# A change to a kernel

A Trainium2 kernel in Tile. Each change is traced through the code before it is run; then its result is given, and at the end why.

## The inputs

From the reference program:

~~~python
kernel_name = 'mk_sandwich_d2_jaxref_r8_4a3301'
~~~

The reference program's inputs, by name, type and shape:

~~~text
L0_attn_x: float32 [2, 1024, 128]
L0_attn_Wq: float32 [512, 128]
L0_attn_Wk: float32 [512, 128]
L0_attn_Wv: float32 [1024, 128]
L0_ffn_gate_w: float32 [8, 128]
L0_ffn_w1: float32 [8, 128, 128]
L0_ffn_b1: float32 [8, 128]
L0_ffn_w2: float32 [8, 128, 128]
L0_ffn_b2: float32 [8, 128]
L0_ffn_w3: float32 [8, 128, 128]
L0_ffn_b3: float32 [8, 128]
L0_ffn_sw1: float32 [256, 128]
L0_ffn_sw2: float32 [256, 128]
L0_ffn_sw3: float32 [128, 256]
L1_attn_Wq: float32 [128, 128]
L1_attn_bq: float32 [128]
L1_attn_Wk: float32 [128, 128]
L1_attn_bk: float32 [128]
L1_attn_Wv: float32 [128, 128]
L1_attn_bv: float32 [128]
L1_attn_Wo: float32 [128, 128]
L1_attn_bo: float32 [128]
L1_ffn_wqkv: float32 [2, 128, 1536]
L1_ffn_q_scale: float32 [2, 64]
L1_ffn_k_scale: float32 [2, 64]
L1_ffn_wo: float32 [2, 512, 128]
L1_ffn_ln_g: float32 [2, 128]
L1_ffn_ln_b: float32 [2, 128]
L1_ffn_w1: float32 [2, 128, 682]
L1_ffn_b1: float32 [2, 682]
L1_ffn_w2: float32 [2, 341, 128]
L1_ffn_b2: float32 [2, 128]
~~~

## The kernel

This version passes the check below. Parts that the changes do not touch are left out, as marked.

~~~python
from contextlib import ExitStack
from itertools import chain
import numpy as np
import concourse.bass as bass
import concourse.tile as tile
from concourse import mybir
from concourse._compat import with_exitstack
F32 = mybir.dt.float32
F32R = mybir.dt.float32r
F16 = mybir.dt.float16
BF16 = mybir.dt.bfloat16
I32 = mybir.dt.int32
# ... lines 13 to 15 left out
PSUM = bass.MemoryType.PSUM
ENGINES = [getattr(mybir.EngineType, n) for n in ("PE", "DVE", "Activation", "Pool")]
B, N, D = 2, 1024, 128
NT = N // 128
# ... lines 20 to 23 left out
class Core:
    def __init__(self, tc, A):
        self.tc, self.nc, self.A = tc, tc.nc, A
        self.last = {}
    def pool(self, name, bufs, side, **kw):
        return self.tc.tile_pool(name=name, bufs=bufs, side=side, reuse_waits="tile", **kw)
    def psum(self, name, bufs):
        return self.tc.tile_pool(name=name, bufs=bufs, space=PSUM, reuse_waits="tile")
    def f(self, ap):
        return ap.bitcast(F32)
    def mm3(self, out, lh, ll, rh, rl, start=True, stop=True, **kw):
        mm = self.nc.tensor.matmul
        mm(out, lh, rh, start=start, stop=False, **kw)
        mm(out, lh, rl, start=False, stop=False, **kw)
        mm(out, ll, rh, start=False, stop=stop, **kw)
# ... lines 39 to 46 left out
        for _ in range(3):
# ... lines 48 to 51 left out
    def exp_tables(self, after=None):
# ... lines 53 to 56 left out
    def ln_stats(self, pool, src, T=NT, newton=False):
        nc = self.nc
        st = pool.tile([128, T, 6], F32, name="ln_st")
        mv = pool.tile([128, T, 2], F32, name="ln_mv")
        for t in range(T):
            nc.vector.bn_stats(st[:, t, :], src(t))
            nc.vector.bn_aggr(mv[:, t, :], st[:, t, :])
        rs = pool.tile([128, T], F32, name="ln_rs")
        nc.vector.tensor_scalar(rs, mv[:, :, 1], EPS, None, ALU.add)
        if newton:
            return mv, self.rsqrt(pool, rs, T, EPS)
        rstd = pool.tile([128, T], F32, name="ln_rstd")
        nc.gpsimd.tensor_tensor(rstd, rs, self.nhalf[:, :T], ALU.pow)
        return mv, rstd
# ... lines 71 to 77 left out
    def ln_tokens(self, pool, src, name):
        mv, rstd = self.ln_stats(pool, lambda t: src[:, t, :])
        xn = pool.tile([128, NT, D], F32, name=name)
# ... lines 81 to 83 left out
    def ln_to(self, pool, dst, src, mv, rstd, scalar=False):
        if scalar:
            T = len(dst)
            nb = pool.tile([128, T], F32, name="ln_nb")
            self.nc.vector.scalar_tensor_tensor(nb, mv[:, :T, 0], -1.0, rstd[:, :T], ALU.mult, ALU.mult)
        for t, y in enumerate(dst):
            if scalar:
                self.nc.scalar.activation(y, src(t), AF.Identity, scale=rstd[:, t : t + 1], bias=nb[:, t : t + 1])
            else:
                self.ln_apply(y, src(t), mv, rstd, t)
# ... lines 94 to 98 left out
    def queue(self, f, *args):
        traced = self.nc.cur_bb.bb.instructions
        start = len(traced)
        r = self.behind(f, *args)
        for i in traced[start:]:
            if i.engine in ENGINES:
                self.last[i.engine] = i
        return r
    def add_ln_steps(self, pool, X, src, T, t0):
        mv, rstd = self.ln_stats(pool, src, T)
        yield
        y = pool.tile([128, T, D], F32, name="ln_y")
        self.ln_to(pool, [y[:, t, :] for t in range(T)], src, mv, rstd, True)
        yield
        self.nc.vector.tensor_tensor(X[:, t0 : t0 + T, :], X[:, t0 : t0 + T, :], y, ALU.add)
    def add_ln(self, pool, X, src, T=NT, t0=0, y=None, scalar=False):
        nc = self.nc
        mv, rstd = self.ln_stats(pool, src, T)
        if y is None:
            y = pool.tile([128, T, D], F32, name="ln_y")
        self.ln_to(pool, [y[:, t, :] for t in range(T)], src, mv, rstd, scalar)
        nc.vector.tensor_tensor(X[:, t0 : t0 + T, :], X[:, t0 : t0 + T, :], y, ALU.add)
    def split_r(self, hi, lo, src):
        a = self.nc.scalar.copy(hi, src)
        return a, self.nc.vector.tensor_tensor(lo, src, self.f(hi) if hi.dtype == F32R else hi, ALU.subtract)
    def transposed(self, ps_pool, xn, c):
        ps = ps_pool.tile([128, 512], F32, name="sm")
        for i in range(4):
            self.nc.tensor.transpose(ps[:, 128 * i : 128 * i + 128], xn[:, 4 * c + i, :], self.ident)
        return ps
    def split_T(self, pool, ps_pool, xn, name):
        h = pool.tile([128, N], F32R, name=name + "h")
        l = pool.tile([128, N], F32R, name=name + "l")
        for c in range(2):
            ps = self.transposed(ps_pool, xn, c)
            s = slice(512 * c, 512 * c + 512)
            self.split_r(h[:, s], l[:, s], ps)
        return h, l
def phase1(k, X):
    nc, A = k.nc, k.A
    H, R = 8, 64
    QSCALE = 16.0
    MSCALE = 64.0
    with ExitStack() as es:
        pool = lambda name, bufs: es.enter_context(k.pool(name, bufs, "left"))
        wp = pool("p1w", 1)
        xp = pool("p1x", 1)
# ... lines 146 to 151 left out
        ps_sm = k.ps_sm
        big = lambda: ps_big.tile([128, 2, 512], F32, name="big")
        flat = lambda ps: ps.rearrange("p a n -> p (a n)")
        w = tp.tile([128, 2, 512], F32, name="w")
        nc.sync.dma_start(w, A["t_wqk"])
        wqh = tp.tile([128, 2, 512], F16, name="wqh")
        wql = tp.tile([128, 2, 512], F16, name="wql")
        wv = tp.tile([128, H, D], F32, name="wv")
        wvh = wp.tile([128, H, D], F16, name="wvh")
        wvl = wp.tile([128, H, D], F16, name="wvl")
        V = [[wp.tile([128, NT, 2, D + 1], F16, name=f"V{i}{n}") for n in "hl"] for i in range(2)]
        mz = [wp.tile([128, 4, 128], F16, name=f"mz{i}") for i in range(2)]
        ones = wp.tile([128, 128], F16, name="ones")
        def scaled(hi, lo, src, scale):
            a = nc.scalar.activation(hi, src, AF.Copy, scale=scale)
            return a, nc.vector.scalar_tensor_tensor(lo, src, scale, hi, ALU.mult, ALU.subtract)
        S = {}
        def tokens(b):
            xn = tp.tile([128, NT, D], F32, name="xn")
            xTh, xTl = x2.tile([128, N], F16, name="xTh"), x2.tile([128, N], F16, name="xTl")
            for c in range(2):
                src = X[:, NT * b + 4 * c : NT * b + 4 * c + 4, :]
                mv, rstd = k.ln_stats(x2, lambda t: src[:, t, :], 4, False)
                yield
                k.ln_to(x2, [xn[:, 4 * c + t, :] for t in range(4)], lambda t: src[:, t, :], mv, rstd, scalar=b == 1)
                s = slice(512 * c, 512 * c + 512)
                yield
                hi, _ = k.split_r(xTh[:, s], xTl[:, s], k.transposed(ps_sm, xn, c))
                S["first"] = S.get("first", hi)
            S["x", b] = xTh, xTl
        def project(pair, which):
            b, a = pair // 4, pair % 4
            xTh, xTl = S["x", b]
            ps = big()
            ws = slice(128 * a, 128 * a + 128)
            for c in range(2):
                s = slice(512 * c, 512 * c + 512)
                k.mm3(ps[:, c, :], wqh[:, which, ws], wql[:, which, ws], xTh[:, s], xTl[:, s])
            n = "qk"[which]
            hi, lo = qp.tile([128, N], F16, name=n + "h"), qp.tile([128, N], F16, name=n + "l")
            S[n, pair] = hi, lo
            scaled(hi, lo, flat(ps), QSCALE / VSCALE)
        def values_of(pair, c):
            b, a = pair // 4, pair % 4
            xTh, xTl = S["x", b]
            vh, vl = V[pair % 2]
            ps = big().rearrange("p a (t n) -> p (a t) n", t=2)
            hs = slice(2 * a, 2 * a + 2)
            for i in range(4):
                ts = slice(512 * c + 128 * i, 512 * c + 128 * i + 128)
                k.mm3(ps[:, i, :], xTh[:, ts], xTl[:, ts], wvh[:, hs, :], wvl[:, hs, :])
            src = ps.rearrange("p t (e d) -> p t e d", e=2)
            s = slice(4 * c, 4 * c + 4)
            k.split_r(vh[:, s, :, :D], vl[:, s, :, :D], src)
        rows = (slice(0, 64), slice(64, 128))
        def maxima(n):
# ... lines 208 to 210 left out
            ps = big()
            for e, r in enumerate(rows):
# ... lines 213 to 215 left out
            S["red"] = nc.vector.tensor_reduce(S["n", u][:, i // 2, c, :], ps, AX.X, ALU.max, negate=True)
            if i == 7:
                negated(u)
        def negated(u):
            nm = S.pop(("n", u))
            nb = up.tile([128, 4, 2], F32, name="nb")
            nc.vector.tensor_tensor(nb, nm[:, :, 0, :], nm[:, :, 1, :], ALU.min)
            nc.vector.tensor_scalar(mz[u % 2][:, :, 0:128:64], nb, 1.0 / MSCALE, None, ALU.mult)
        def as_rows(u):
            z = mz[u % 2]
            ps = flat(big())[:, :512]
            for i in range(4):
                nc.tensor.matmul(ps[:, 128 * i : 128 * i + 128], z[:, i, :], k.ident16, start=True, stop=True)
            S["m", u] = up.tile([128, 512], F16, name="mrow")
            nc.scalar.copy(S["m", u], ps)
        def scores(n):
            u, j = n // 8, n % 8
            pair, c = u // 2, u % 2
            (qh, ql), (kh, kl), m = S["q", pair], S["k", pair], S["m", u]
            ks, qs = slice(128 * j, 128 * j + 128), slice(512 * c, 512 * c + 512)
            st = big()
            for i, (l, r) in enumerate(((kh, qh), (kh, ql), (kl, qh), (ones, m))):
                for e, d in enumerate(rows):
                    nc.tensor.matmul(
                        st[:, e, :], l[d, :] if i == 3 else l[d, ks], r[d, :] if i == 3 else r[d, qs], start=i == 0, stop=i == 3
                    )
            p = pp.tile([128, 2, 512], F32, name="p", bufs=3)
            S["exp"] = nc.scalar.activation(p, st, AF.Exp, scale=QSCALE**-2)
            hl = pp.tile([128, 2, 2, 512], F16, name="hl", bufs=18)
            nc.scalar.copy(hl[:, 0], p)
            S["lo"] = nc.gpsimd.tensor_tensor(hl[:, 1], p, hl[:, 0], ALU.subtract)
            S["p", n] = hl
        def values(n):
            u, i = n // 8, n % 8
            pair, c, e = u // 2, u % 2, i % 2
            t = 4 * c + i // 2
            vh, vl = V[pair % 2]
            S["u", n] = po = ps_u.tile([128, D + 1], F32, name="pu") if n % 2 else ps_sm.tile([128, D + 1], F32, name="sm")
            ts = slice(128 * (t % 4), 128 * (t % 4) + 128)
            for j in range(NT):
                hl = S["p", 8 * u + j]
                k.mm3(po, hl[:, 0, e, ts], hl[:, 1, e, ts], vh[:, j, e, :], vl[:, j, e, :], start=j == 0, stop=j == NT - 1)
        def accumulate(n):
            u, i = n // 8, n % 8
            pair, c, e = u // 2, u % 2, i % 2
            b, h, t = pair // 4, 2 * (pair % 4) + e, 4 * c + i // 2
            po = S.pop(("u", n))
            ri = up.tile([128, 1], F32, name="ri")
            nc.vector.reciprocal(ri, po[:, D : D + 1])
            acc = k.acc
            if h == 0:
                nc.vector.tensor_scalar(acc[:, t, :], po[:, :D], ri, None, ALU.mult)
            else:
                nc.vector.scalar_tensor_tensor(acc[:, t, :], po[:, :D], ri, acc[:, t, :], ALU.mult, ALU.add)
            if h == H - 1 and i == 7:
                args = X, lambda t: acc[:, 4 * c + t, :], 4, NT * b + 4 * c
# ... lines 272 to 278 stand in the diff
            nc.gpsimd.memset(mz[i], 0.0)
            nc.gpsimd.memset(V[i][0][:, :, :, D : D + 1], VSCALE)
            nc.gpsimd.memset(V[i][1][:, :, :, D : D + 1], 0.0)
        for _ in tokens(0):
            pass
        scaled(wqh, wql, w, VSCALE)
        with k.tc.issue_after(S["first"].ins):
            nc.scalar.dma_start(wv, A["t_wv"])
            k.rest(nc.scalar)
        yield "main"
        ps_big = es.enter_context(k.psum("p1b", 3))
        ps_u = es.enter_context(k.psum("p1u", 1))
        for i in range(2):
            project(0, i)
        done = 0
        ahead = 12
        lag = 9
        for m in range(steps + lag + 1):
            if m == 0:
                while done < 8:
                    k.queue(maxima, done)
                    done += 1
                k.queue(as_rows, 0)
                k.behind(scaled, wvh, wvl, wv, VSCALE)
            if m < steps:
                k.queue(scores, m)
            if m == 100:
                projecting.close()
            while done < min(steps, m + 1 + ahead):
                k.queue(maxima, done)
                done += 1
            if 0 <= m - lag - 1 < steps:
                k.queue(accumulate, m - lag - 1)
            if "finish" in S and m % 2:
                k.queue(next, S["finish"], None)
            if 0 <= m - lag < steps:
                k.queue(values, m - lag)
            if m % 8 == 4 and m + 4 < steps:
                k.queue(as_rows, m // 8 + 1)
            if m % 16 in (1, 3) and m // 16 + 1 < B * H // 2:
                k.queue(project, m // 16 + 1, m % 16 // 2)
            if m == 22:
                more = tokens(1)
            if m in (22, 26, 30, 36, 42):
                k.queue(next, more, None)
            if m in (2, 4):
# ... lines 325 to 378 stand in the diff
            ps = ps_sm.tile([128, NT, E], F32, name="sm")
            for t in range(NT):
                nc.tensor.matmul(ps[:, t, :], xT[:, 128 * t : 128 * t + 128], gwT, start=True, stop=True)
            m = gp.tile([128, NT], F32, name="m")
            nc.vector.tensor_reduce(m, ps, AX.X, ALU.max)
# ... lines 384 to 389 stand in the diff
            nc.vector.tensor_reduce(m, ex, AX.X, ALU.add)
            ri = gp.tile([128, NT], F32, name="ri")
# ... lines 392 to 552 stand in the diff
    with ExitStack() as es:
        pool = lambda name, bufs: es.enter_context(k.pool(name, bufs, "left"))
        cp = pool("p3c", 1)
        xp = pool("p3x", 1)
        ps_sm = k.ps_sm
        work = lambda: xp.tile([128, NT, D], F32, name="work")
        causal = cp.tile([128, 2, 128], BF16, name="causal")
        nc.gpsimd.dma_start(causal, A["c_causal"])
        identb = cp.tile([128, 128], BF16, name="identb")
        nc.vector.tensor_copy(identb, k.ident)
        pick = cp.tile([128, 4], F32, name="pick")
        nc.sync.dma_start(pick, A["c_pick3"])
        bias = cp.tile([96, 2, G], F32, name="bias")
        nc.sync.dma_start(bias, A["t_bqk3"])
        scale = HD**-0.5
        nc.vector.tensor_scalar(bias[:, 0, :], bias[:, 0, :], scale, None, ALU.mult)
        bvo = cp.tile([128, 2, D], F32, name="bvo")
        for i, n in enumerate(("bv", "bo")):
            nc.sync.dma_start(bvo[:, i, :], A["L1_attn_" + n].partition_broadcast(128))
        wqk = {}
        for i, n in enumerate("qk"):
            w = work().rearrange("p t d -> p (t d)")[:, : G * 96].rearrange("p (g m) -> p g m", g=G)
            nc.sync.dma_start(w, A["t_wqk3"][:, i])
            h = cp.tile([128, G, 96], F32R, name=n + "wh")
            l = cp.tile([128, G, 96], F32R, name=n + "wl")
            if n == "q":
                nc.vector.tensor_scalar(w, w, scale, None, ALU.mult)
            k.split_r(h, l, w)
            wqk[n] = h, l
            yield
        wvo = {}
        for n in "vo":
            w = work()[:, 0, :]
            nc.sync.dma_start(w, A["L1_attn_W" + n])
            h = cp.tile([128, D], F32R, name=f"w{n}h")
            l = cp.tile([128, D], F32R, name=f"w{n}l")
            k.split_r(h, l, w)
            wvo[n] = h, l
            yield
        S = {}
        def tokens(b):
            Xb = X[:, NT * b : NT * b + NT, :]
            mv, rstd = k.ln_stats(xp, lambda t: Xb[:, t, :])
            yield
            xn = work()
            xTh = xp.tile([128, N], F32R, name="xTh")
            xTl = xp.tile([128, N], F32R, name="xTl")
            S["x", b] = xTh, xTl
            for c in range(2):
                for t in range(4 * c, 4 * c + 4):
                    k.ln_apply(xn[:, t, :], Xb[:, t, :], mv, rstd, t)
                yield
                ps = k.transposed(ps_sm, xn, c)
                s = slice(512 * c, 512 * c + 512)
                k.split_r(xTh[:, s], xTl[:, s], ps)
                yield
        yield from tokens(0)
        yield "main"
        wp = pool("p3w", 1)
# ... lines 612 to 619 left out
        def bank():
            turn[0] += 1
            other = turn[0] * 3 % 6 < 3 and not turn[1]
            return pz.tile([128, 512], F32, name="bankz") if other else pb.tile([128, 512], F32, name="bank")
        of = (vp, wp)
        V = [of[i].tile([128, NT, 16, HD + 1], F32, name=f"V{i}") for i in range(2)]
        V16 = [of[i].tile([128, NT, 16, 32], F16, name=f"W{i}") for i in range(2)]
        mx = wp.tile([128, G, NT, 32], F16, name="mx")
        nc.sync.dma_start(mx, A["c_mx3"])
        mx2 = wp.tile([128, 2, 4, 4], F16, name="mx2")
        ao = [k.acc, wp.tile([128, NT, D], F32, name="ao")]
# ... lines 631 to 634 left out
        def values_of(b):
            xTh, xTl = S["x", b]
            for c in range(2):
                ps = ps_sm.tile([128, 4, D], F32, name="sm")
                for i in range(4):
                    ts = slice(512 * c + 128 * i, 512 * c + 128 * i + 128)
                    k.mm3(ps[:, i, :], xTh[:, ts], xTl[:, ts], *wvo["v"])
                for i in range(4):
                    hd = lambda ap: ap.rearrange("p (h d) -> p h d", d=HD)
                    nc.vector.tensor_tensor(V[b][:, 4 * c + i, :, 0:HD], hd(ps[:, i, :]), hd(bvo[:, 0, :]), ALU.add)
                v, h = V[b][:, 4 * c : 4 * c + 4, :, 0:HD], V16[b][:, 4 * c : 4 * c + 4]
                nc.scalar.copy(h[:, :, :, 0:HD], v)
                nc.gpsimd.tensor_tensor(h[:, :, :, HD + 1 : 2 * HD + 1], v, h[:, :, :, 0:HD], ALU.subtract)
                yield
        def make(u, n):
            b, g = u // G, u % G
            xTh, xTl = S["x", b]
            wh, wl = wqk[n]
            i = 0 if n == "q" else 1
            stk = qp.tile([128, N], F16, name=n + "st", bufs=3 if n == "q" else 1)
            S["dma"] = nc.sync.dma_start(stk[96:128, :], A["c_rows3"][i, g])
            bc = bias[:, i, g : g + 1]
            lo = slice(32, 64) if n == "q" else slice(64, 96)
            for c in range(2):
                s = slice(512 * c, 512 * c + 512)
                ps = bank()
                k.mm3(ps[:96, :], wh[:, g, :], wl[:, g, :], xTh[:, s], xTl[:, s])
                nc.scalar.activation(stk[:96, s], ps[:96, :], AF.Identity, bias=bc)
                nc.vector.scalar_tensor_tensor(stk[lo, s], ps[lo, :], bc[lo, :], stk[lo, s], ALU.add, ALU.subtract)
            if n == "k":
                kz = qp.tile([128, 4, N], F16, name="kz")
                for a in range(4):
                    if u and a < 2:
                        S["kz"] = nc.gpsimd.tensor_scalar(kz[:, a, :], stk, pick[:, a : a + 1], None, ALU.mult)
                    else:
                        nc.vector.tensor_scalar(kz[:, a, :], stk, pick[:, a : a + 1], None, ALU.mult)
                stk = kz
            S[n, u] = stk
        units = []
        for t in range(NT):
            for e in range(t // 4 + 1):
                m = {1: 4, 2: 2}.get(t + 1 - 4 * e, 1)
                units += [(t, e, a, m) for a in range(0, 4, m)]
        def max_pass(u, i):
            t, e, a0, m = units[i]
# ... lines 680 to 704 left out
        def scores(n):
# ... lines 706 to 720 left out
            hl = None
            if n % 2 == 0:
                hl = pp.tile([128, 2, 4, 512], F16, name="hl", bufs=2)
# ... lines 724 to 726 left out
        def values(n):
# ... lines 728 to 733 left out
            pt, hl, s, w = S.pop(("p", n))
            parts = [(V[b], lambda a: pt[:, a, :w])]
            if hl is not None:
                parts = [(V16[b], lambda a, i=i: hl[:, i, a, :w]) for i in (1, 0)]
# ... lines 738 to 757 left out
            ps = ps_sm.tile([128, 4, 4, 32], F32, name="sm")
# ... lines 759 to 770 left out
        def finish(b, c):
            oh = op.tile([128, 512], F32R, name="oh", bufs=1)
            ol = op.tile([128, 512], F32R, name="ol", bufs=1)
            k.split_r(oh, ol, k.transposed(ps_sm, ao[b], c))
            ps = ps_sm.tile([128, 4, D], F32, name="sm")
            for i in range(4):
                ts = slice(128 * i, 128 * i + 128)
                k.mm3(ps[:, i, :], oh[:, ts], ol[:, ts], *wvo["o"])
            y = op.tile([128, 4, D], F32, name="y")
            nc.vector.tensor_tensor(y, ps, bvo[:, 1, :].unsqueeze(1).to_broadcast([128, 4, D]), ALU.add)
            k.add_ln(op, X, lambda t: y[:, t, :], 4, NT * b + 4 * c, y=y)
# ... lines 782 to 785 left out
        ahead = 12
        for n in "qk":
            make(0, n)
        done = 0
        later = chain(tokens(1), values_of(1))
# ... lines 791 to 814 left out
def phase4(k, X):
    nc, A = k.nc, k.A
    H, HD, HID = 8, 64, 341
    with ExitStack() as es:
        pool = lambda name, bufs: es.enter_context(k.pool(name, bufs, "right"))
        cp = pool("p4c", 1)
        ps_sm = k.ps_sm
# ... lines 822 to 832 left out
        F = [X[:, NT * b : NT * b + NT, :] for b in range(B)]
        def normalize(b):
            nc.sync.dma_start(kept[:, NT * b : NT * b + NT, :], F[b])
            mv, rstd = k.ln_stats(cp, lambda t: F[b][:, t, :])
# ... lines 837 to 842 left out
        def weights(l, own, work):
            def split(pool, name, shape, dt, src, **kw):
                w = work(shape)
                nc.sync.dma_start(w, src)
                if dt == F16:
                    nc.gpsimd.tensor_scalar(w, w, OSCALE, None, ALU.mult)
                h, lo = pool.tile(shape, dt, name=name + "h"), pool.tile(shape, dt, name=name + "l")
                nc.scalar.copy(h, w)
                nc.gpsimd.tensor_tensor(lo, w, k.f(h) if dt == F32R else h, ALU.subtract)
                return h, lo
# ... lines 853 to 865 left out
            w1 = split(own, "w1", [128, 6, D], F32R, A["t_f1"][l])
            yield
            w2 = split(own, "w2", [128, 3, D], F32R, A["t_f2"][l])
# ... lines 869 to 871 left out
        S = {}
# ... lines 873 to 901 left out
        for _ in normalize(1):
# ... lines 903 to 905 left out
        wp = pool("p4w", 1)
        sp = pool("p4s", 2)
        ps = [es.enter_context(k.psum(f"p4{n}", b)) for n, b in zip("xyz", (3, 3, 1))]
# ... lines 909 to 911 left out
            return ps[turn[0] // 3].tile([128, 512], F32, name="b1")
# ... lines 913 to 919 left out
        from_sm = lambda shape, dt: ps_sm.tile(shape, dt, name="sm")
# ... lines 921 to 928 left out
        K = [wp.tile([128, H, 192], F16, name=f"K{i}") for i in range(RK)]
        V = [wp.tile([128, H, HD + 1], F32, name=f"V{i}") for i in range(RV)]
# ... lines 931 to 956 left out
        def stage_a(i):
            l, b, t = where(i)
            wqh, wql, tab = W[l][0], W[l][1], W[l][9]
            hTh, hTl = S["h", l, b, t // 4]
            ts = slice(128 * (t % 4), 128 * (t % 4) + 128)
            rot = ep.tile([128, 2, H, HD], F32, name="rot")
            t2 = ep.tile([128, 2, H, HD], F32, name="t2")
            sq = sq_place
            for j in range(2):
                pj = bank("a")
                js = slice(512 * j, 512 * j + 512)
                k.mm3(pj, hTh[:, ts], hTl[:, ts], wqh[:, js], wql[:, js])
                pv = heads(pj)
                nc.scalar.activation(sq[:, j], pv, AF.Square)
                bc = lambda ap, m: ap.unsqueeze(1).to_broadcast([128, H, m])
                nc.vector.tensor_tensor(rot[:, j], pv, bc(tab[:, 2 * j, t, :], HD), ALU.mult)
                halves = lambda ap: ap.rearrange("p h (e d) -> p h e d", e=2)
                sin = tab[:, 2 * j + 1, t, :].rearrange("p (e d) -> p e d", e=2).unsqueeze(1).to_broadcast([128, H, 2, 32])
                nc.vector.tensor_tensor(halves(t2[:, j]), halves(pv)[:, :, ::-1, :], sin, ALU.mult)
            S["a", i] = rot, t2, sq
# ... lines 977 to 1024 left out
        def stage_b2(i):
# ... lines 1026 to 1028 left out
            ts = slice(128 * (t % 4), 128 * (t % 4) + 128)
# ... lines 1030 to 1041 left out
        def stage_c(i):
            l, b, t = where(i)
            k0 = i % RK
            Q, Qz = S["q", i]
            mk = mask0 if t == 0 else mask
            for g in range(2):
                pg = bank("c").rearrange("p (h n) -> p h n", h=4)
                nc.tensor.matmul(pg, identb, bc4(mk[:, 0, :]), start=True, stop=False)
                for h in range(4 * g, 4 * g + 4):
                    for w in range(2):
                        nc.tensor.matmul(
                            pg[64 * w : 64 * w + 64, h % 4, :],
                            Qz[:, h, 64 * w : 64 * w + 64],
                            K[k0][:, h, 64 * w : 64 * w + 128],
                            start=False,
                            stop=h % 4 == 3,
                            tile_position=(0, 64 * w),
                        )
                nc.vector.tensor_reduce(mz[i % 2][:, 4 * g : 4 * g + 4], pg, AX.X, ALU.max, negate=True)
            S["z", i] = mz[i % 2]
            if t < NT - 1:
                dst = Kc[b] if t == 3 else K[(i + 1) % RK][:, :, 0:64]
                if ENG["kc"] == "a":
                    keep(nc.scalar.activation(dst, K[k0][:, :, 128:192], AF.Copy, scale=fac[:, t : t + 1]))
                else:
                    keep(nc.vector.tensor_scalar(dst, K[k0][:, :, 128:192], fac[:, t : t + 1], None, ALU.mult))
# ... lines 1068 to 1073 left out
        def stage_d(i):
# ... lines 1075 to 1079 left out
            for g in range(2):
                st = bank("d").rearrange("p (h w n) -> p h w n", h=4, w=2)
                nc.tensor.matmul(st, identb, bc4(mk[:, 1, :]), start=True, stop=False)
                for j in range(4):
                    h = 4 * g + j
                    nc.tensor.matmul(st[:, j, :, :], pick[:, h, :], mT, start=False, stop=False)
                    for w in range(2):
                        kw = K[k0][:, h, 64 * w : 64 * w + 128]
# ... lines 1088 to 1129 left out
        def stage_g(l, b, t0, T, last):
# ... lines 1131 to 1135 left out
            def place(name, other):
# ... lines 1137 to 1139 left out
                return sp.tile([128, 512], F32, name=name, bufs=1)
# ... lines 1141 to 1146 left out
            mv, rstd = k.ln_stats(sp, lambda t: hc[:, t, :], T)
# ... lines 1148 to 1185 left out
            yT = place("hc", "sq")[:, :n]
# ... lines 1187 to 1192 left out
            if l == 1:
# ... lines 1194 to 1196 left out
                mv, rstd = k.ln_stats(sp, lambda t: F[b][:, t0 + t, :], T)
# ... lines 1198 to 1215 left out
        while i < 32 + late[-1] or gens:
            if i == 2:
                own = es.enter_context(k.pool("p4v", 1, "right"))
            if i == 12:
                gens.append(weights(1, own, lambda shape: ep.tile(shape, F32, name="t2")))
# ... lines 1221 to 1234 left out
            if 0 <= n < 32:
                l, b, t = where(n)
                if n in ENDS:
                    T = n - ([-1] + ENDS)[ENDS.index(n)]
# ... lines 1239 to 1241 left out
def tile_kernel(ctx: ExitStack, tc: tile.TileContext, A, out, first=1, last=4):
    nc = tc.nc
    k = Core(tc, A)
    const = ctx.enter_context(tc.tile_pool(name="const", bufs=1))
    X = const.tile([128, B * NT, D], F32, name="X")
    tokens = lambda t: A["L0_attn_x"].rearrange("b (t p) d -> p (b t) d", p=128)[:, t, :]
# ... lines 1248 to 1250 left out
    k.ident = const.tile([128, 128], F32, name="ident")
# ... lines 1252 to 1260 left out
    k.tri = const.tile([128, 8, 8], F32, name="tri")
    k.bsel = const.tile([128, 8], F32, name="bsel")
    k.acc = const.tile([128, NT, D], F32, name="acc")
    k.ps_sm = ctx.enter_context(tc.tile_pool(name="ps_sm", bufs=1, space=PSUM))
# ... lines 1265 to 1274 left out
    k.later = []
# ... lines 1276 to 1280 left out
    for i, g in enumerate(gens):
        while not ready[i]:
            prepare(i)
        def tick(*after):
            with ExitStack() as es:
                for ins in after:
                    es.enter_context(tc.issue_after(ins.ins))
                prepare(i + 1)
        k.tick = tick
        for _ in g:
# ... lines 1291 to 1297 left out
def consts():
# ... lines 1299 to 1301 left out
    bsel = np.zeros((128, 8), np.float32)
# ... lines 1303 to 1306 left out
    tri = np.tril(np.ones((8, 8), np.float32), -1)
# ... lines 1308 to 1310 left out
    rows = np.zeros((2, 4, 4, 8, N), np.float16)
# ... lines 1312 to 1370 left out
    w1 = a["L1_ffn_w1"].reshape(2, 128, 2, 341)
# ... lines 1372 to 1394 left out
~~~

## The check

Each version is built for the chip and then run in the instruction-level simulator with its race detector on. The run must end, and the outputs must be finite and agree with the reference within bounds. A version can fail by a data race, a semaphore race, a deadlock, NaN or inf, wrong values, a read of memory that it has not written, or a refusal by the build. The simulator fills memory that was never written with NaN and refuses most reads of bytes that still belong to an earlier tile. Tile gives a tile its slot at its first write; tiles of one tag take their slots in the order in which the code first writes them, while other ready work may be reordered; a deadlock over slots is found when the kernel is built.

## Change 1, to the kernel above

~~~diff
--- before.py
+++ after.py
@@ -272,7 +272,7 @@
                 if b == 0 or c == 0:
                     S["finish"] = k.add_ln_steps(xp, *args)
                 else:
-                    k.later.append(lambda pool: k.add_ln(pool, *args, scalar=True))
+                    k.later.append(lambda pool: k.add_ln_steps(pool, *args))
         steps = B * H // 2 * 16
         nc.gpsimd.memset(ones, MSCALE)
         for i in range(2):
@@ -325,54 +325,57 @@
                 k.queue(values_of, 0, m // 2 - 1)
             if m % 16 in (13, 15) and m // 16 + 1 < B * H // 2:
                 k.queue(values_of, m // 16 + 1, m % 16 // 2 - 6)
-            if m in (72, 76, 80, 84, 88, 92) or m >= 101 and m % 2 == 0:
+            if m in (72, 76, 82, 86, 92) or m >= 101 and m % 2 == 0:
                 k.queue(k.tick)
-def np_halves(w):
-    v = w.rearrange("p t d -> p (t d)")
-    return [v[:, 512 * i : 512 * i + 512].rearrange("p (t d) -> p t d", d=64) for i in range(2)]
 def phase2(k, X):
     nc, A = k.nc, k.A
     E = 8
+    WS = 64.0
     with ExitStack() as es:
         pool = lambda name, bufs: es.enter_context(k.pool(name, bufs, "right"))
         sp = pool("p2s", 1)
         gp = pool("p2g", 1)
+        lp = pool("p2l", 2)
         dp = es.enter_context(k.tc.tile_pool(name="p2d", bufs=2, space=bass.MemoryType.DRAM))
         ps_sm = k.ps_sm
         big = lambda: ps_big.tile([128, 2, 512], F32, name="big")
         flat = lambda ps: ps.rearrange("p a n -> p (a n)")
-        work = lambda: gp.tile([128, NT, 128], F32, name="work")
+        work = lambda **kw: gp.tile([128, NT, 128], F32, name="work", **kw)
         gb = sp.tile([128, 4 * E], F32, name="gb")
         nc.sync.dma_start(gb, A["t_gb"])
         gwT = gb[:, 0:E]
         b1 = lambda e: gb[:, E + e : E + e + 1]
-        b2 = lambda e: gb[:, 2 * E + e : 2 * E + e + 1]
+        bs = sp.tile([128, 2, E], F32, name="bs")
         W = {}
-        def load(pool, n, m, raw, split=nc.vector):
-            w = raw[:, :m, :]
+        def load(n, m):
+            w = work(bufs=2)[:, :m, :]
             nc.sync.dma_start(w, A["t_" + n])
-            yield
-            h, l = pool.tile([128, m, D], F32R, name=n + "h"), pool.tile([128, m, D], F32R, name=n + "l")
-            nc.scalar.copy(h, w)
-            split.tensor_tensor(l, w, k.f(h), ALU.subtract)
+            return n, m, w
+        def parts(n, m, w):
+            h, l = sp.tile([128, m, D], F16, name=n + "h"), sp.tile([128, m, D], F16, name=n + "l")
+            nc.scalar.activation(h, w, AF.Copy, scale=WS)
+            nc.vector.scalar_tensor_tensor(l, w, WS, h, ALU.mult, ALU.subtract)
             W[n] = h, l
         S = {}
         def tokens(b, xp):
             Xb = X[:, NT * b : NT * b + NT, :]
-            mv, rstd = k.ln_stats(gp, lambda t: Xb[:, t, :])
-            yield
-            xn = work()
-            xT = xp.tile([128, N], F32, name="xT")
-            xTh = xp.tile([128, N], F32R, name="xTh")
-            xTl = xp.tile([128, N], F32R, name="xTl")
-            S[b] = xT, xTh, xTl
-            k.ln_to(gp, [xn[:, t, :] for t in range(NT)], lambda t: Xb[:, t, :], mv, rstd, scalar=True)
-            yield
+            xn = work(bufs=2)
+            xT = gp.tile([128, N], F32, name="xT")
+            xTh, xTl = xp.tile([128, N], F16, name="xTh"), xp.tile([128, N], F16, name="xTl")
+            S[b] = [xT, xTh, xTl]
+            ln = []
+            for c in range(2):
+                ln.append(k.ln_stats(lp, lambda t: Xb[:, 4 * c + t, :], 4))
+                yield
+            for c in range(2):
+                ts = range(4 * c, 4 * c + 4)
+                k.ln_to(lp, [xn[:, t, :] for t in ts], lambda t: Xb[:, 4 * c + t, :], *ln[c], scalar=True)
+                yield
             for c in range(2):
                 s = slice(512 * c, 512 * c + 512)
                 ps = k.transposed(ps_sm, xn, c)
+                k.split_r(xTh[:, s], xTl[:, s], ps)
                 nc.scalar.copy(xT[:, s], ps)
-                k.split_r(xTh[:, s], xTl[:, s], xT[:, s])
                 yield
         def gates(b, xp):
             xT = S[b][0]
@@ -384,6 +387,7 @@
             bc = lambda ap: ap.unsqueeze(2).to_broadcast([128, NT, E])
             lg = gp.tile([128, NT, E], F32, name="lg")
             nc.vector.tensor_tensor(lg, ps, bc(m), ALU.subtract)
+            yield
             ex = gp.tile([128, NT, E], F32, name="ex")
             nc.scalar.activation(ex, lg, AF.Exp)
             yield
@@ -392,161 +396,201 @@
             nc.vector.reciprocal(ri, m)
             sc = gp.tile([128, NT, E], F32, name="sc")
             nc.vector.tensor_tensor(sc, ex, bc(ri), ALU.mult)
-            cmp, c2 = (work_.rearrange("p t (i e) -> p t i e", e=E) for work_ in np_halves(work()))
+            yield
+            cmp, c2 = (gp.tile([128, NT, E, E], F32, name=n) for n in ("cmp", "c2"))
             mine = sc.unsqueeze(3).to_broadcast([128, NT, E, E])
             other = sc.unsqueeze(2).to_broadcast([128, NT, E, E])
+            nc.vector.tensor_tensor(c2, other, mine, ALU.is_equal)
+            nc.gpsimd.tensor_tensor(c2, c2, k.tri.unsqueeze(1).to_broadcast([128, NT, E, E]), ALU.mult)
             nc.vector.tensor_tensor(cmp, other, mine, ALU.is_gt)
-            nc.vector.tensor_tensor(c2, other, mine, ALU.is_equal)
-            yield
-            nc.vector.tensor_tensor(c2, c2, k.tri.unsqueeze(1).to_broadcast([128, NT, E, E]), ALU.mult)
-            nc.vector.tensor_tensor(cmp, cmp, c2, ALU.add)
+            yield
+            nc.gpsimd.tensor_tensor(cmp, cmp, c2, ALU.add)
+            yield
             rank = gp.tile([128, NT, E], F32, name="rank")
             nc.vector.tensor_reduce(rank, cmp, AX.X, ALU.add)
-            rows = work()
-            nc.gpsimd.memset(rows, 0.0)
-            for o in (0, 32):
-                nc.vector.tensor_scalar(rows[:, :, o : o + E], rank, 1.5, None, ALU.is_lt)
-            nc.vector.tensor_tensor(rows[:, :, 64 : 64 + E], sc, rows[:, :, 0:E], ALU.mult)
-            yield
-            rT = xp.tile([128, N], F32R, name="rT")
-            sT = gp.tile([128, N], F32, name="sT")
+            rows = gp.tile([128, NT, 64], F32, name="rows")
+            if b == 0:
+                nc.gpsimd.memset(rows, 0.0)
+            nc.vector.tensor_scalar(rows[:, :, 0:E], rank, 1.5, None, ALU.is_gt)
+            nc.vector.tensor_scalar(rank, rank, 1.5, None, ALU.is_lt)
+            nc.vector.tensor_tensor(rows[:, :, 32 : 32 + E], sc, rank, ALU.mult)
+            yield
+            nT = xp.tile([E, N], F32, name="nT")
+            sT = gp.tile([64, N], F32, name="sT")
             for c in range(2):
                 s = slice(512 * c, 512 * c + 512)
-                ps = k.transposed(ps_sm, rows, c)
-                nc.scalar.copy(rT[0:64, s], ps[0:64, :])
-                nc.scalar.copy(sT[64 : 64 + E, s], ps[64 : 64 + E, :])
+                ps = ps_sm.tile([128, 512], F32, name="sm")
+                for i in range(4):
+                    nc.tensor.transpose(ps[0:64, 128 * i : 128 * i + 128], rows[:, 4 * c + i, :], k.ident)
+                nc.scalar.copy(nT[:, s], ps[0:E, :])
+                nc.scalar.copy(sT[32 : 32 + E, s], ps[32 : 32 + E, :])
                 yield
             sd = dp.tile([E, N], F32, name="sd")
-            nc.sync.dma_start(sd, sT[64 : 64 + E, :])
-            S[b] += rT, sd
-        b3n = sp.tile([128, D], F32, name="b3n")
-        b3r = sp.tile([128, D], F32R, name="b3r")
-        b3s = sp.tile([128, E, D], F32R, name="b3s")
-        def biases():
-            nc.gpsimd.memset(b3n, 0.0)
-            nc.sync.dma_start(b3n[0:E, :], A["L0_ffn_b3"])
-            nc.sync.dma_start(b3n[32 : 32 + E, :], A["L0_ffn_b3"])
-            nc.vector.tensor_copy(b3r, b3n)
-            nc.vector.tensor_tensor(b3r[32:64, :], b3n[32:64, :], k.f(b3r[32:64, :]), ALU.subtract)
-            bc = lambda ap, d: ap.unsqueeze(d).to_broadcast([128, E, D])
-            nc.vector.tensor_tensor(b3s, bc(k.f(b3r), 1), bc(k.bsel, 2), ALU.mult)
-        for n in ("sw", "w1", "w3"):
-            yield from load(sp, n, 6 if n == "sw" else E, work(), nc.gpsimd)
-            yield
-        biases()
+            nc.sync.dma_start(sd, sT[32 : 32 + E, :])
+            S[b] += [nT, sd]
+        def constants():
+            z = sp.tile([128, E], F32, name="z")
+            zh, zl = sp.tile([128, E], F16, name="zh"), sp.tile([128, E], F16, name="zl")
+            nc.scalar.activation(z, gb[:, E : 2 * E], AF.Silu)
+            k.split_r(zh, zl, z)
+            yield
+            ps = ps_sm.tile([128, E], F32, name="sm")
+            for e in range(E):
+                k.mm3(ps[:, e : e + 1], *wl("w2", e), zh[:, e : e + 1], zl[:, e : e + 1])
+            cz = sp.tile([128, E], F32, name="cz")
+            nc.vector.tensor_tensor(cz, ps, bs[:, 0, :], ALU.add)
+            nc.vector.scalar_tensor_tensor(cz, cz, -WS, bs[:, 1, :], ALU.mult, ALU.mult)
+            yield
+            ps = ps_sm.tile([E, 128], F32, name="sm")
+            nc.tensor.transpose(ps, cz, k.ident)
+            S["c"] = sp.tile([E, 128], F32, name="cT")
+            nc.scalar.copy(S["c"], ps)
+        w = None
+        for n in ("sw", "w1", "w3", "w2"):
+            later = load(n, 6 if n == "sw" else E)
+            if w:
+                parts(*w)
+            w = later
+            yield
+        parts(*w)
+        nc.vector.tensor_scalar(bs[:, 0, :], gb[:, 2 * E : 3 * E], WS, None, ALU.mult)
+        nc.vector.tensor_scalar(bs[:, 1, :], gb[:, 3 * E : 4 * E], 1 / WS, None, ALU.mult)
+        yield
         x0 = pool("p2x", 1)
-        yield
         yield from tokens(0, x0)
         yield from gates(0, x0)
         yield "main"
         ps_big = es.enter_context(k.psum("p2b", 3))
         xp = pool("p2z", 2)
         vp = pool("p2v", 2)
-        op = pool("p2o", 2)
-        wp = pool("p2w", 1)
         x1 = pool("p2y", 1)
-        def outs(b):
-            S[b] += (xp.tile([128, N], F32, name="yT"),)
         wl = lambda n, i: (W[n][0][:, i, :], W[n][1][:, i, :])
-        def product(ps, w, hi, lo, start=True):
+        def product(ps, w, hi, lo, stop=True):
             for c in range(2):
                 s = slice(512 * c, 512 * c + 512)
-                k.mm3(ps[:, c, :], *w, hi[:, s], lo[:, s], start=start)
+                k.mm3(ps[:, c, :], *w, hi[:, s], lo[:, s], stop=stop)
         def tile_of(name, dt=F32, **kw):
             return vp.tile([128, N], dt, name=name, **kw)
         def fetch(b, e):
-            if e >= 0:
-                sb = tile_of("sb")
+            if e < E:
+                sb = tile_of("sb", bufs=3)
                 S["dma"] = nc.sync.dma_start(sb, S[b][4][e, :].partition_broadcast(128))
                 S["s", b, e] = sb
-        def stage_a(b, e):
-            xT, xTh, xTl = S[b][:3]
-            if e < 0:
-                S["x", b, e] = xTh, xTl
-                return
-            xs = tile_of("xs")
-            nc.vector.tensor_tensor(xs, xT, S.pop(("s", b, e)), ALU.mult)
-            xh, xl = tile_of("xh", F32R, bufs=3), tile_of("xl", F32R, bufs=3)
-            nc.scalar.copy(xh, xs)
-            S["xl"] = nc.gpsimd.tensor_tensor(xl, xs, k.f(xh), ALU.subtract)
-            S["x", b, e] = xh, xl
-        def stage_b(b, e):
-            xh, xl = S.pop(("x", b, e))
-            p1, p3 = big(), big()
-            h = tile_of("h")
-            hh, hl = tile_of("hh", F32R), tile_of("hl", F32R)
-            x3 = tile_of("x3")
-            if e < 0:
-                product(p1, wl("sw", e + 2), xh, xl)
-                S["silu"] = nc.scalar.activation(x3, flat(p1), AF.Silu)
-                product(p3, wl("sw", e + 4), xh, xl)
-                nc.vector.tensor_tensor(h, flat(p3), x3, ALU.mult)
-            else:
-                product(p1, wl("w1", e), xh, xl)
-                S["silu"] = silu = nc.scalar.activation(h, flat(p1), AF.Silu, bias=b1(e))
+        def split(b, e, h, lo):
+            hh, hl = tile_of("hh", F16, bufs=3), tile_of("hl", F16, bufs=3)
+            S["h", b, e] = hh, hl
+            nc.scalar.copy(hh, h)
+            S["split"] = lambda: lo.tensor_tensor(hl, h, hh, ALU.subtract)
+        def first(b, e):
+            p = big()
+            product(p, wl("w1", e) if e < E else wl("sw", e - E), *S[b][1:3])
+            h = tile_of("h", bufs=3)
+            if e < E:
+                nc.vector.tensor_tensor(h, flat(p), S["s", b, e], ALU.mult)
+                silu = nc.scalar.activation(h, h, AF.Silu, bias=b1(e), scale=1 / WS)
                 if (b, e) == units[-1]:
                     k.exp_tables(silu)
-                rT = S[b][3]
+                split(b, e, h, nc.gpsimd)
+            else:
+                nc.scalar.activation(h, flat(p), AF.Silu, scale=1 / WS)
+            S["g", b, e] = h
+        def third(b, e):
+            p = big()
+            product(p, wl("w3", e) if e < E else wl("sw", e - E + 2), *S[b][1:3])
+            if e < E:
+                x3 = tile_of("x3", bufs=3)
+                nc.vector.tensor_tensor(x3, flat(p), S.pop(("s", b, e)), ALU.mult)
+            else:
+                x3 = S["g", b, e]
+                nc.vector.scalar_tensor_tensor(x3, flat(p), 1 / WS, x3, ALU.mult, ALU.mult)
+            S["x3", b, e] = x3
+        def second(b, e):
+            hh, hl = S.pop(("h", b, e))
+            p = big()
+            if e == E:
                 for c in range(2):
-                    nc.tensor.matmul(p3[:, c, :], b3s[0:64, e, :], rT[0:64, 512 * c : 512 * c + 512], start=True, stop=False)
-                product(p3, wl("w3", e), xh, xl, start=False)
-            nc.scalar.copy(hh, h)
-            S["hl"] = nc.vector.tensor_tensor(hl, h, k.f(hh), ALU.subtract)
-            if e >= 0:
-                nc.scalar.copy(x3, flat(p3))
-            S["h", b, e] = hh, hl, x3
-        def stage_c(b, e):
-            hh, hl, x3 = S.pop(("h", b, e))
+                    nc.tensor.matmul(p[:, c, :], S["c"], S[b][3][:, 512 * c : 512 * c + 512], start=True, stop=False)
+            for c in range(2):
+                s = slice(512 * c, 512 * c + 512)
+                k.mm3(p[:, c, :], *(wl("w2", e) if e < E else wl("sw", e - E + 4)), hh[:, s], hl[:, s], start=e != E)
             yT = S[b][5]
-            p2 = big()
-            product(p2, wl("sw", e + 6) if e < 0 else wl("w2", e), hh, hl)
-            if e == -2:
-                nc.scalar.copy(yT, flat(p2))
+            start = (b, e) in (units[0], units[E + 2])
+            if e >= E:
+                if start:
+                    nc.vector.tensor_scalar(yT, flat(p), 1 / WS, None, ALU.mult)
+                else:
+                    nc.vector.scalar_tensor_tensor(yT, flat(p), 1 / WS, yT, ALU.mult, ALU.add)
                 return
-            if e < 0:
-                nc.vector.tensor_tensor(yT, flat(p2), yT, ALU.add)
-                return
-            y = op.tile([128, N], F32, name="y")
-            nc.vector.scalar_tensor_tensor(y, flat(p2), b2(e), x3, ALU.add, ALU.mult)
-            (nc.gpsimd if e % 2 else nc.vector).tensor_tensor(yT, yT, y, ALU.add)
+            y = yT if start else tile_of("y")
+            nc.vector.scalar_tensor_tensor(y, flat(p), bs[:, 0, e : e + 1], S.pop(("x3", b, e)), ALU.add, ALU.mult)
+            if not start:
+                S["add"] = lambda: (nc.vector if e in (4, E - 1) else nc.gpsimd).tensor_tensor(yT, yT, y, ALU.add)
+        def scaled(b, e):
+            x3 = S["x3", b, e]
+            if e < E:
+                nc.scalar.activation(x3, x3, AF.Identity, bias=bs[:, 1, e : e + 1], scale=WS**-2)
+            else:
+                split(b, e, x3, nc.gpsimd)
         def finish(b):
             yT = S[b][5]
             for c in range(2):
-                ps = ps_sm.tile([128, 4, 128], F32, name="sm")
+                ps = ps_sm.tile([128, 4, D], F32, name="sm")
                 for i in range(4):
                     t = 4 * c + i
                     nc.tensor.transpose(ps[:, i, :], yT[:, 128 * t : 128 * t + 128], k.ident)
-                k.add_ln(xp, X, lambda t: ps[:, t, :], 4, NT * b + 4 * c)
-        units = [(b, e) for b in range(B) for e in range(-2, E)]
+                y = xp.tile([128, 4, D], F32, name="yt")
+                nc.scalar.copy(y, ps)
+                yield
+                yield from k.add_ln_steps(xp, X, lambda t: y[:, t, :], 4, NT * b + 4 * c)
+                yield
+        def pending(name):
+            if name in S:
+                S.pop(name)()
+        units = [(0, e) for e in range(E + 2)] + [(1, e) for e in (E, E + 1, *range(E))]
         n = len(units)
-        ahead = chain(tokens(1, x1), gates(1, x1))
-        for i in range(-2, n + 3):
-            if i == -2:
-                for _ in load(wp, "w2", E, work(), nc.gpsimd):
-                    pass
+        def ahead():
+            for f in k.later:
+                yield from f(xp)
+                yield
+            k.later.clear()
+            yield from tokens(1, x1)
+            yield from gates(1, x1)
+        more = ahead()
+        consts = constants()
+        done = iter(())
+        for i in range(-3, n + 3):
+            if 0 <= i < n and i % (E + 2) == 0:
+                S[units[i][0]] += [xp.tile([128, N], F32, name="yT")]
             if 0 <= i < n:
-                if units[i][1] == -2:
-                    outs(units[i][0])
-                stage_b(*units[i])
+                k.queue(first, *units[i])
+            k.queue(pending, "split")
             if 0 <= i - 1 < n:
-                stage_c(*units[i - 1])
-            if i + 2 < n:
-                stage_a(*units[i + 2])
-            if 0 <= i + 4 < n:
-                fetch(*units[i + 4])
-            if i == 2:
-                for f in k.later:
-                    f(xp)
-                k.later.clear()
-            if i >= 2:
-                next(ahead, 0)
-                next(ahead, 0)
+                k.queue(scaled, *units[i - 1])
+                if units[i - 1][1] >= E:
+                    k.queue(pending, "split")
+            k.queue(pending, "add")
+            if i >= 0:
+                k.queue(next, more, None)
+                k.queue(next, done, None)
+            if 1 <= i <= 5:
+                k.queue(next, consts, None)
+            if 0 <= i - 2 < n:
+                k.queue(second, *units[i - 2])
+            if 0 <= i < n:
+                k.queue(third, *units[i])
+            if 0 <= i + 3 < n:
+                k.queue(fetch, *units[i + 3])
+            if i >= 0:
+                k.queue(next, more, None)
+                k.queue(next, done, None)
             for b in range(B):
-                if i - 2 == units.index((b, E - 1)):
-                    finish(b)
+                if i - 2 == (E + 2) * (b + 1) - 1:
+                    done = finish(b)
             if i >= 13:
-                k.tick(S["silu"], S["dma"], S["xl"], S["hl"])
-                k.tick(S["silu"], S["dma"], S["xl"], S["hl"])
+                k.queue(k.tick)
+                k.queue(k.tick)
+        for _ in done:
+            pass
 def phase3(k, X):
     nc, A = k.nc, k.A
     G, HD = 4, 8
~~~

### Trace

1. The hunks in order.
   - Phase 1: the deferred `k.add_ln` becomes the generator `k.add_ln_steps`.
   - Tick schedule: six early ticks become five, at m = 72, 76, 82, 86, 92.
   - Phase 2 setup: `np_halves` goes, and `lp` (bufs 2), `bs` and `work(bufs=2)` arrive. Weights become F16 pairs scaled by 64.
   - `tokens`: `xT` moves to `gp`, and statistics are taken in two halves through `lp`.
   - `gates`: own tiles `cmp`, `c2`, `rows` [128, 8, 64], `nT`, `sT`; the memset of `rows` gains a condition.
   - `constants`: builds the correction `S["c"]`.
   - Stages: `first`, `third`, `second`, `scaled`, `split`, with a new unit order, generator `finish`, and queued main loop.

2. Deferred generator. `b == 0 or c == 0` sends only (b, c) = (1, 1) to `k.later`, so there is one entry. `ahead` does `yield from f(xp)`, so the body really runs, and it comes before `tokens(1, x1)` reads X. Closed by that order.

3. Are early ticks able to read X for batch 0 before phase 1 finishes it? `phase2` yields four times in the load loop and once after `bs`, so `tokens(0)` starts on the sixth resume. Five early ticks reach only the weights; the sixth printed tick is at m = 102. The last accumulate of batch 0 is n = 63, at m = 73, with its `finish` steps at m = 73, 75 and 77. Closes on the printed ticks.

4. Weight buffers. `load` fills `work(bufs=2)` one ahead of `parts`, so at most two raw tiles are held: sw and w1, then w1 and w3, then w3 and w2. Two slots suffice.

5. Is `S[1]` complete when `yT` is appended at i = 10? `ahead` yields 2 + 1 for the deferred norm, 6 in `tokens`, 8 in `gates` (after lg, ex, sc, cmp, the add, rows, and twice in the transpose loop): 17. The 18th resume appends `[nT, sd]`. Two resumes per trip from i = 0 put the 18th at the second slot of i = 8. `fetch` first needs `S[1][4]` for units[12] = (1, 0), at i = 9. `yT` at i = 10 becomes index 5. The count fits by one trip.

6. Stage rotation. At i, `fetch` takes unit i+3 after `third` pops unit i, so three `sb` tiles are live (i+1..i+3) against `bufs=3`. `first(i)` and `third(i)` are consumed by `scaled` at i+1 and `second` at i+2; `h`, `x3` and `hh` have three slots each. PSUM: three `big` tiles of two banks plus one `sm` is seven banks of eight.

7. `second` and the last add. For (1, 7) it runs at i = 21 and stores `S["add"]`; i = 22 runs `k.queue(pending, "add")` before `k.queue(next, done, None)`. `finish(1)` was assigned at the end of i = 21, so it reads the final `yT`. For batch 0, `second(0, 9)` is at i = 11 and `finish(0)` starts at i = 12. Closed.

8. Scaling. For an expert, p2 carries 64·(w2 h) and `bs[:, 0]` carries 64·b2; x3 becomes w3x/64 + b3/64 through `scale=WS**-2` and `bs[:, 1]`. The factors cancel. An unselected expert contributes (w2 silu(b1) + b2)·b3; `cz` is −64 times that, multiplied by `nT`, and unit e = E is multiplied by 1/WS. That is consistent, provided `gb[:, 3E:4E]` holds b3; the host lines packing `t_gb` are left out.

9. `constants` is resumed at i = 1..5 with two yields, so `S["c"]` exists at i = 3 and `second(0, 8)` needs it at i = 10. The K = 8 matmul has both operands starting at partition 0 with 8 partitions. Closed.

10. Transposes in `gates`: `ps[0:64, ...]` from `rows[:, 4 * c + i, :]`, a [128, 64] input, gives 64 partitions. Results are read at partitions 0..7 and 32..39. `sT[32 : 32 + E]` is written before the DMA to `sd` reads it, and no other rows of `sT` are read.

11. Who writes all 64 columns of `rows`? The transposes read columns 0..63 of each token block. Written per call are `rows[:, :, 0:E]` (0..7) and `rows[:, :, 32 : 32 + E]` (32..39). Columns 8..31 and 40..63 come only from
    `if b == 0:` / `nc.gpsimd.memset(rows, 0.0)`.
    For b = 0 the memset covers everything.

12. For b = 1, `gates(1, x1)` calls `rows = gp.tile([128, NT, 64], F32, name="rows")` again. This is a new tile of the same tag in a one-slot pool, so it takes the slot of the b = 0 tile after that one is released. Its first write is the `ALU.is_gt` into columns 0..7. No instruction writes columns 8..31 and 40..63 under this tile; the zeros there were written for the earlier tile.

13. Does the read avoid those columns? No: the operand ends in `:`, so all 64 are read by each of the eight transposes at b = 1. The unused result rows never reach a copy, so numbers would be unaffected, but the read itself happens. The check refuses most reads of bytes that still belong to an earlier tile. The first such transpose falls on the resume after the `rows` yield: resume 16 of `ahead`, the second of i = 7, well before the end.

14. Could another fault come earlier? Pool `lp` holds two statistics sets against two slots, so no slot cycle appears. Elementwise work on GpSimd uses SBUF operands only (`c2`, `cmp`, `h`, `hh`, `yT`), matching the Trainium skill's PSUM page, which bars GpSimd from PSUM. VectorE instructions with PSUM inputs have only one such tensor. Pool totals cannot be formed from the printed lines.

15. Ranking: the partial write of `rows` at b = 1 is certain on every schedule, since no ordering gives those columns a writer in that tile. The `t_gb` contents and total space remain unseen. The forecast is a simulator refusal of the transpose's read in the second batch's gates.

Verdict before the run: it reads memory that it has not written, or goes out of bounds (chance of passing: 8 in 100).

### Result

The version passed the check. It also gave the right result on a Trainium2 chip.

## Why change 1 passed

A near version deadlocked:

~~~text
DeadlockException: Deadlock detected!
Tile ln_mv_5512 (needed by I-5514, InstBNStatsAggregate from kernel.py::63) is waiting for a slot of tag 'ln_mv' (without tag= or offset=, a tile's tag is its name) of pool 'p2g' (bufs=1); all of that tag's slots are held by ln_mv_5406.
Tile pu_5592 (needed by I-5593, InstMatmult from kernel.py::36) is waiting for a slot of tag 'pu' (without tag= or offset=, a tile's tag is its name) of pool 'p1u' (bufs=1); all of that tag's slots are held by pu_5486.
If the tiles on a line above must be live at the same time, raise bufs= for their tag or give some of them another tag.
[cut]
~~~

From that version to this one:

~~~diff
--- before.py
+++ after.py
@@ -336,4 +336,5 @@
         sp = pool("p2s", 1)
         gp = pool("p2g", 1)
+        lp = pool("p2l", 2)
         dp = es.enter_context(k.tc.tile_pool(name="p2d", bufs=2, space=bass.MemoryType.DRAM))
         ps_sm = k.ps_sm
@@ -365,9 +366,9 @@
             ln = []
             for c in range(2):
-                ln.append(k.ln_stats(gp, lambda t: Xb[:, 4 * c + t, :], 4))
+                ln.append(k.ln_stats(lp, lambda t: Xb[:, 4 * c + t, :], 4))
                 yield
             for c in range(2):
                 ts = range(4 * c, 4 * c + 4)
-                k.ln_to(gp, [xn[:, t, :] for t in ts], lambda t: Xb[:, 4 * c + t, :], *ln[c], scalar=True)
+                k.ln_to(lp, [xn[:, t, :] for t in ts], lambda t: Xb[:, 4 * c + t, :], *ln[c], scalar=True)
                 yield
             for c in range(2):
~~~

The easiest break was over slots in `tokens`. `ln.append(k.ln_stats(lp, ...))` runs for both halves before the first `k.ln_to(lp, ...)`, so two `ln_mv` tiles are live together. `lp = pool("p2l", 2)` gives that tag two slots; `ln_rstd`, also read by `ln_to`, gets two as well.

The near version took these tiles from `gp`, one slot per tag. Its message shows `ln_mv_5512`, needed by a `bn_aggr`, waiting on `ln_mv_5406`. Likely these are the second and first half. The holder's reader, the VectorE instruction writing `ln_nb`, is traced after that aggregate, and `queue` is evidently meant to keep such order per engine (`behind` is not printed). The `pu` line is likely a consequence: the instructions of `accumulate` that read `pu_5486` and so free it, the `reciprocal` and the update of `acc`, are also VectorE work.

The deciding rule is in the message: tiles of one tag that must live together need that many slots.

`rows` also holds. Its tag has one slot, so batch 1 reuses batch 0's bytes. Columns 8..31 and 40..63 keep the memset's zeros, and the run accepted the read. Only transposed rows 0..7 and 32..39 are copied out.

The trace in hindsight. Steps 11 to 13 found that `if b == 0:` guards the only full write of `rows`, which is true, but step 13 turned it into a certain refusal. It assumed that a transpose's read of columns that still count as the earlier tile's must be refused. The run refutes that for these transposes: the check refuses most such reads, not all. The printed code shows the intent: `rows` has one slot in `gp`, its shape never changes, and apart from the memset both calls write the same columns, so the zeros stay. Step 15's forecast of a refusal falls with it; the partial write itself is still certain on every schedule.

Step 14 closed the real risk in one clause, "no slot cycle appears". The count of two was right, but it never set out that both `ln_stats` calls precede the first `ln_to`, which, with the per-engine order that `queue` evidently keeps, is why one slot fails here.

The resume counts of step 5 (17 yields, completion on the 18th at i = 8) recount correctly.

To carry over. When a generator is split so that all statistics are taken before any is applied, count the live tiles per tag against `bufs`. A partial rewrite of a one-slot tag whose untouched columns were zeroed once is not a certain refusal where, as here, only `nc.tensor.transpose` reads those columns, as its input; the check still refuses most reads of an earlier tile's bytes.
